# A change to a kernel

A Trainium2 kernel in Tile for eight cores. Each change is traced through the code before it is run; then its result is given, and at the end why.

## The inputs

From the reference program:

~~~python
kernel_name = 'mk_rec_standalone_d1_rec_r8_242de6'
_drawn_inputs = setup_float32
def setup_float32(seed: int=0):
    np.random.seed(seed)
    _w = jnp.asarray
    def _rec_inputs():
        import jax
        import jax.numpy as jnp
        _rk = jax.random.key(0)
        r_x = -0.000718957 + 1.00057 * jax.random.normal(jax.random.fold_in(_rk, 1), (512, 40, 32), jnp.float32)
        return r_x
    r_x = _rec_inputs()
    def _L0_rec_setup():
        import jax, jax.numpy as jnp
        import numpy as np
        B, F0, D = (256, 40, 32)
        LAYER0, LAYER1 = (128, 128)
        key = jax.random.key(0)
        k1, k2, k3 = jax.random.split(key, 3)
        x = jax.random.normal(k1, (B, F0, D), dtype=jnp.float32)
        W0 = jax.random.normal(k2, (F0, F0, LAYER0), dtype=jnp.float32) * 0.05
        b0 = jnp.zeros((LAYER0,), dtype=jnp.float32)
        W1 = jax.random.normal(k3, (F0, LAYER0 // 2, LAYER1), dtype=jnp.float32) * 0.05
        b1 = jnp.zeros((LAYER1,), dtype=jnp.float32)
        return {'x': x, 'W0': W0, 'b0': b0, 'W1': W1, 'b1': b1}
    _L0_rec_all = _L0_rec_setup()
    _L0_rec_in = {k: v for k, v in _L0_rec_all.items() if k in ('W0', 'b0', 'W1', 'b1')}
    del _L0_rec_all
    return {'r_x': r_x, 'L0_rec_W0': _L0_rec_in['W0'], 'L0_rec_b0': _L0_rec_in['b0'], 'L0_rec_W1': _L0_rec_in['W1'], 'L0_rec_b1': _L0_rec_in['b1']}
def setup_float32(seed=0):
    import zlib
    import numpy as np
    out = dict(_drawn_inputs(seed))
    spreads = {'L0_rec_b0': (0.0, 0.312), 'L0_rec_b1': (0.0, 0.1)}
    factors = {}
    for name, (base, spread) in spreads.items():
        noise = np.random.default_rng([zlib.crc32(name.encode()), seed]).standard_normal(out[name].shape)
        drawn = base * np.exp(spread * noise) if base else spread * noise
        out[name] = jnp.asarray(drawn.astype(out[name].dtype))
    for name, factor in factors.items():
        out[name] = (out[name] * factor).astype(out[name].dtype)
    return out
def setup_inputs():
    return {k: jnp.asarray(v).astype(jnp.bfloat16) for k, v in setup_float32(0).items()}
~~~

## The kernel

This version passes the check below.

~~~python
import numpy as np
import ml_dtypes
from concourse import bass, mybir
from concourse.kernels.custom_comms.mesh import tile_mesh_allgather_device
BF = mybir.dt.bfloat16
F32 = mybir.dt.float32
ACTF = mybir.ActivationFunctionType
ALU = mybir.AluOpType
AX = mybir.AxisListType
F, D, S = 40, 32, 128
NB = 64
NT0 = 8
KROWS = [128] * 5 + [120] * 3
CHUNKS = [16, 16, 16, 16]
def input_shard_spec():
    return {"r_x": (("core_a", "core_b", "hbm"), None, None)}
def _pairs():
    rows = {}
    for t, (i0, j0) in enumerate(((0, 8), (0, 24), (8, 16), (16, 24))):
        for p in range(128):
            rows[t, p] = (i0 + p // 16, j0 + p % 16)
    for p in range(128):
        h, q = divmod(p, 64)
        rows[4, p] = (8 + 16 * h + q // 8, 32 + q % 8)
    for g in range(3):
        for q in range(40):
            for u in range(3):
                if 3 * g + u < 8:
                    rows[5 + u, 40 * g + q] = (q, 8 * (q // 8) + 3 * g + u)
    assert len(rows) == 960
    return rows
def _consts():
    rows = _pairs()
    sel = np.zeros((128, NT0, 128), np.float32)
    cd = np.zeros((128, NT0, 56), np.float32)
    for (t, p), (i, j) in rows.items():
        for base in (0, 64):
            sel[base + i, t, p] = 1.0
            sel[base + j, t, p] = 1.0
        if i == j:
            cd[p, t, 16 + i] = 1.0
        else:
            cd[p, t, 16 + i] = -1.0
            cd[p, t, 16 + j] = -1.0
    for i in range(F):
        for base in (0, 64):
            sel[base + i, 7, 80 + i] = 1.0
    for p in range(64, 80):
        cd[p, 7, p - 64] = 1.0
    selh = np.zeros((128, 4, 128), np.float32)
    for p in range(128):
        for J in range(4):
            selh[4 * (p % 16) + J, J, p] = 1.0
    ident = np.eye(128, dtype=np.float32)
    bf = ml_dtypes.bfloat16
    return (sel.astype(bf).reshape(128, -1),
            np.concatenate([cd.reshape(128, -1), selh.reshape(128, -1), ident], 1).astype(bf))
def _ap(t, offset, dims):
    return bass.AP(tensor=t.tensor, offset=t.offset + offset, ap=[list(d) for d in dims])
def kernel(tc, ins, outs):
    nc = tc.nc
    x, w0, b0, w1, b1 = (ins[k][:] for k in ("r_x", "L0_rec_W0", "L0_rec_b0", "L0_rec_W1", "L0_rec_b1"))
    out = outs[0]
    c_sel, c_rest = _consts()
    d_sel = nc.inline_tensor(c_sel, name="c_sel")
    d_rest = nc.inline_tensor(c_rest, name="c_rest")
    R = S
    with (
        tc.sbuf_pool(name="const", bufs=1) as cp,
        tc.sbuf_pool(name="work", bufs=2) as wp,
        tc.tile_pool(name="scr", bufs=1, space=bass.MemoryType.DRAM) as dp,
        tc.psum_pool(name="ps_a", bufs=2) as pa,
        tc.psum_pool(name="ps_b", bufs=1) as pb,
        tc.psum_pool(name="ps_c", bufs=2) as pc,
    ):
        xd = [dp.tile([F, 512], BF, name=f"xd{c}") for c in range(4)]
        sel = cp.tile([128, NT0, 128], BF, name="sel")
        rest = cp.tile([128, NT0 * 56 + 512 + 128], BF, name="rest")
        cd = rest[:, 0:NT0 * 56].rearrange("p (t m) -> p t m", t=NT0)
        selh = rest[:, NT0 * 56:NT0 * 56 + 512].rearrange("p (j m) -> p j m", j=4)
        ident = rest[:, NT0 * 56 + 512:]
        xt = cp.tile([128, NB * D], BF, name="xt")
        wn = cp.tile([128, NT0, 128], BF, name="wn")
        wt = cp.tile([128, NT0, 128], BF, name="wt")
        v = cp.tile([128, NT0, 128], BF, name="v")
        w1s = cp.tile([128, 20, 128], BF, name="w1s")
        bias_b = cp.tile([128, 2], BF, name="bias_b")
        bias = cp.tile([128, 2], F32, name="bias")
        xa = cp.tile([128, 5, NB * D], BF, name="xa")
        ysum0 = cp.tile([128, NB], BF, name="ysum0")
        ysum1 = cp.tile([128, NB], BF, name="ysum1")
        mine = cp.tile([NB, 192], BF, name="mine")
        every = cp.tile([NB, 8, 192], BF, name="every")
        nc.scalar.dma_start(out=sel[:].rearrange("p t m -> p (t m)"), in_=d_sel[:, :])
        for base in (0, 64):
            nc.sync.dma_start(
                out=xt[base:base + F, :].rearrange("p (b d) -> p b d", d=D),
                in_=_ap(x, 0, [[D, F], [F * D, NB], [1, D]]))
        rw = lambda r: r * R
        for t, (i0, j0) in enumerate(((0, 8), (0, 24), (8, 16), (16, 24))):
            e = nc.sync if t < 3 else nc.scalar
            e.dma_start(out=wn[:, t, :], in_=_ap(w0, rw(40 * i0 + j0), [[rw(40), 8], [R, 16], [1, R]]))
            e.dma_start(out=wt[:, t, :], in_=_ap(w0, rw(40 * j0 + i0), [[R, 8], [rw(40), 16], [1, R]]))
        for h in range(2):
            i0 = 8 + 16 * h
            nc.gpsimd.dma_start(out=wn[64 * h:64 * h + 64, 4, :], in_=_ap(w0, rw(40 * i0 + 32), [[rw(40), 8], [R, 8], [1, R]]))
            nc.gpsimd.dma_start(out=wt[64 * h:64 * h + 64, 4, :], in_=_ap(w0, rw(40 * 32 + i0), [[R, 8], [rw(40), 8], [1, R]]))
        for g in range(3):
            k = 3 if g < 2 else 2
            nc.gpsimd.dma_start(out=v[40 * g:40 * g + 40, 5:5 + k, :], in_=_ap(w0, rw(3 * g), [[rw(328), 5], [rw(40), 8], [1, k * R]]))
        nc.scalar.dma_start(out=rest[:], in_=d_rest[:, :])
        with nc.allow_non_contiguous_dma(reason="biases"):
            nc.scalar.dma_start(out=bias_b[:, 0:1], in_=_ap(b0, 0, [[1, 128], [1, 1]]))
            nc.scalar.dma_start(out=bias_b[:, 1:2], in_=_ap(b1, 0, [[1, 128], [1, 1]]))
        nc.sync.dma_start(
            out=w1s[:].rearrange("p (i j) s -> p i (j s)", i=5),
            in_=_ap(w1, 0, [[4 * R, 128], [512 * R, 5], [1, 4 * R]]))
        for c in range(4):
            nc.sync.dma_start(
                out=xd[c][:].rearrange("i (b d) -> i b d", d=D),
                in_=_ap(x, c * 16 * F * D, [[D, F], [F * D, 16], [1, D]]))
            for i in range(5):
                nc.sync.dma_start(
                    out=xa[:, i, c * 512:(c + 1) * 512],
                    in_=xd[c][8 * i:8 * i + 8, None, :].to_broadcast([8, 16, 512]))
        nc.vector.tensor_copy(bias[:], bias_b[:])
        dps = pb.tile([128, 128], F32, name="dps", tag="misc")
        for t in range(5):
            nc.vector.tensor_add(v[:, t, :], wn[:, t, :], wt[:, t, :])
        for t in range(NT0):
            kk = KROWS[t] if t < 7 else 80
            nc.tensor.matmul(dps[64:120, :], lhsT=cd[0:kk, t, :], rhs=v[0:kk, t, :], start=t == 0, stop=t == NT0 - 1)
        nc.vector.tensor_copy(v[64:120, 7, :], dps[64:120, :])
        col = 0
        for c, nb in enumerate(CHUNKS):
            n = nb * D
            cs = slice(col, col + n)
            bs = slice(col // D, col // D + nb)
            col += n
            z = wp.tile([128, NT0, n], BF, name="z")
            for t0 in range(0, NT0, 2):
                k = min(2, NT0 - t0)
                sp = pa.tile([128, 2, 512], F32, name="sp", tag="sp")
                for q in range(k):
                    base = 64 * q
                    nc.tensor.matmul(sp[:, q, :n], lhsT=sel[base:base + F, t0 + q, :], rhs=xt[base:base + F, cs], start=True, stop=True)
                nc.scalar.activation(z[:, t0:t0 + k, :], sp[:, 0:k, :n], ACTF.Square)
            h0 = pb.tile([128, 512], F32, name="h0")
            for t in range(NT0):
                nc.tensor.matmul(h0[:, :n], lhsT=v[0:KROWS[t], t, :], rhs=z[0:KROWS[t], t, :], start=t == 0, stop=t == NT0 - 1)
            r0 = wp.tile([128, n], BF, name="r0")
            nc.scalar.activation(r0[:], h0[:, :n], ACTF.Relu, bias=bias[:, 0:1], scale=0.5)
            with nc.allow_low_precision("sums are accumulated in fp32 and rounded once"):
                nc.vector.tensor_reduce(ysum0[64:128, bs], r0[64:128, :].rearrange("p (b d) -> p b d", d=D), axis=AX.X, op=ALU.add)
            hr = wp.tile([128, 4, n], BF, name="hr")
            for J in range(0, 4, 2):
                sp = pa.tile([128, 2, 512], F32, name="sp", tag="sp")
                for q in range(2):
                    nc.tensor.matmul(sp[:, q, :n], lhsT=selh[0:64, J + q, :], rhs=r0[0:64, :], start=True, stop=True)
                nc.scalar.copy(hr[:, J:J + 2, :], sp[:, :, :n])
            h1 = pc.tile([128, 512], F32, name="h1")
            for i in range(5):
                z1 = wp.tile([128, 4, n], BF, name="z1", bufs=3)
                nc.vector.tensor_mul(z1[:], hr[:], xa[:, i, None, cs].to_broadcast([128, 4, n]))
                for J in range(4):
                    nc.tensor.matmul(h1[:, :n], lhsT=w1s[:, 4 * i + J, :], rhs=z1[:, J, :], start=(i, J) == (0, 0), stop=(i, J) == (4, 3))
            r1 = wp.tile([128, n], BF, name="r1")
            nc.scalar.activation(r1[:], h1[:, :n], ACTF.Relu, bias=bias[:, 1:2])
            with nc.allow_low_precision("sums are accumulated in fp32 and rounded once"):
                nc.vector.tensor_reduce(ysum1[:, bs], r1[:].rearrange("p (b d) -> p b d", d=D), axis=AX.X, op=ALU.add)
        yp = pb.tile([NB, 192], F32, name="yp", tag="misc")
        nc.tensor.matmul(yp[:, 0:64], lhsT=ysum0[64:128, :], rhs=ident[64:128, 64:128], start=True, stop=True)
        nc.tensor.matmul(yp[:, 64:192], lhsT=ysum1[:], rhs=ident[:, :], start=True, stop=True)
        nc.vector.tensor_copy(mine[:], yp[:])
        tile_mesh_allgather_device(tc, every[:], mine[:], "R p f -> S p R f", replica_groups=[list(range(8))])
        nc.sync.dma_start(out=out[:, :].rearrange("(r p) f -> p r f", r=8), in_=every[:])
~~~

## The check

Each version is built for the chip and then run in the instruction-level simulator with its race detector on. The run must end, and the outputs must be finite and agree with the reference within bounds. A version can fail by a data race, a semaphore race, a deadlock, NaN or inf, wrong values, a read of memory that it has not written, or a refusal by the build. The simulator fills memory that was never written with NaN and refuses most reads of bytes that still belong to an earlier tile. Tile gives a tile its slot at its first write; tiles of one tag take their slots in the order in which the code first writes them, while other ready work may be reordered; a deadlock over slots is found when the kernel is built.

## Change 1, to the kernel above

~~~diff
--- before.py
+++ after.py
@@ -1,52 +1,52 @@
+from contextlib import ExitStack
 import numpy as np
 import ml_dtypes
 from concourse import bass, mybir
-from concourse.kernels.custom_comms.mesh import tile_mesh_allgather_device
 BF = mybir.dt.bfloat16
 F32 = mybir.dt.float32
 ACTF = mybir.ActivationFunctionType
 ALU = mybir.AluOpType
 AX = mybir.AxisListType
-F, D, S = 40, 32, 128
+F, D, R = 40, 32, 128
 NB = 64
-NT0 = 8
-KROWS = [128] * 5 + [120] * 3
-CHUNKS = [16, 16, 16, 16]
+CHUNKS = [8, 16, 16, 16, 8]
+STARTS = [0, 8, 24, 40, 56]
+NT = 8
+KROWS = [128] * 7 + [112]
+GROUPS = [list(range(8, 40)), list(range(32)), list(range(32)), list(range(24, 40)) + list(range(8))]
+TILE_GROUP = [1, 3, 0, 2, 2, 1, 0, 3]
+RECTS = {0: (0, 8), 1: (0, 24), 2: (16, 24), 5: (8, 16)}
 def input_shard_spec():
     return {"r_x": (("core_a", "core_b", "hbm"), None, None)}
 def _pairs():
     rows = {}
-    for t, (i0, j0) in enumerate(((0, 8), (0, 24), (8, 16), (16, 24))):
+    for t, (i0, j0) in RECTS.items():
         for p in range(128):
             rows[t, p] = (i0 + p // 16, j0 + p % 16)
     for p in range(128):
         h, q = divmod(p, 64)
-        rows[4, p] = (8 + 16 * h + q // 8, 32 + q % 8)
-    for g in range(3):
-        for q in range(40):
-            for u in range(3):
-                if 3 * g + u < 8:
-                    rows[5 + u, 40 * g + q] = (q, 8 * (q // 8) + 3 * g + u)
-    assert len(rows) == 960
+        rows[6, p] = (8 + 16 * h + q // 8, 32 + q % 8)
+    for g in range(4):
+        for q in range(32):
+            for u in range(2):
+                rows[3 + u, 32 * g + q] = (q, 8 * (q // 8) + 2 * g + u)
+    for q in range(64):
+        rows[7, q] = (32 + q // 8, 32 + q % 8)
     return rows
 def _consts():
-    rows = _pairs()
-    sel = np.zeros((128, NT0, 128), np.float32)
-    cd = np.zeros((128, NT0, 56), np.float32)
-    for (t, p), (i, j) in rows.items():
-        for base in (0, 64):
-            sel[base + i, t, p] = 1.0
-            sel[base + j, t, p] = 1.0
+    sel = np.zeros((128, 2, 128), np.float32)
+    cd = np.zeros((128, NT, 48), np.float32)
+    dcol = lambda i: i if i < 32 else i + 8
+    for (t, p), (i, j) in _pairs().items():
+        g = TILE_GROUP[t]
+        s = TILE_GROUP[:t].count(g)
+        sel[32 * g + GROUPS[g].index(i), s, p] = 1.0
+        sel[32 * g + GROUPS[g].index(j), s, p] = 1.0
         if i == j:
-            cd[p, t, 16 + i] = 1.0
+            cd[p, t, dcol(i)] = 1.0
         else:
-            cd[p, t, 16 + i] = -1.0
-            cd[p, t, 16 + j] = -1.0
-    for i in range(F):
-        for base in (0, 64):
-            sel[base + i, 7, 80 + i] = 1.0
-    for p in range(64, 80):
-        cd[p, 7, p - 64] = 1.0
+            cd[p, t, dcol(i)] = -1.0
+            cd[p, t, dcol(j)] = -1.0
     selh = np.zeros((128, 4, 128), np.float32)
     for p in range(128):
         for J in range(4):
@@ -60,11 +60,15 @@
 def kernel(tc, ins, outs):
     nc = tc.nc
     x, w0, b0, w1, b1 = (ins[k][:] for k in ("r_x", "L0_rec_W0", "L0_rec_b0", "L0_rec_W1", "L0_rec_b1"))
-    out = outs[0]
+    out = outs[0][:, :].rearrange("(r p) f -> p r f", r=8)
     c_sel, c_rest = _consts()
     d_sel = nc.inline_tensor(c_sel, name="c_sel")
     d_rest = nc.inline_tensor(c_rest, name="c_rest")
-    R = S
+    NC = len(CHUNKS)
+    ncol = [nb * D for nb in CHUNKS]
+    colsl = [slice(s * D, (s + nb) * D) for s, nb in zip(STARTS, CHUNKS)]
+    bsl = [slice(s, s + nb) for s, nb in zip(STARTS, CHUNKS)]
+    rw = lambda r: r * R
     with (
         tc.sbuf_pool(name="const", bufs=1) as cp,
         tc.sbuf_pool(name="work", bufs=2) as wp,
@@ -72,105 +76,252 @@
         tc.psum_pool(name="ps_a", bufs=2) as pa,
         tc.psum_pool(name="ps_b", bufs=1) as pb,
         tc.psum_pool(name="ps_c", bufs=2) as pc,
+        ExitStack() as late,
     ):
-        xd = [dp.tile([F, 512], BF, name=f"xd{c}") for c in range(4)]
-        sel = cp.tile([128, NT0, 128], BF, name="sel")
-        rest = cp.tile([128, NT0 * 56 + 512 + 128], BF, name="rest")
-        cd = rest[:, 0:NT0 * 56].rearrange("p (t m) -> p t m", t=NT0)
-        selh = rest[:, NT0 * 56:NT0 * 56 + 512].rearrange("p (j m) -> p j m", j=4)
-        ident = rest[:, NT0 * 56 + 512:]
-        xt = cp.tile([128, NB * D], BF, name="xt")
-        wn = cp.tile([128, NT0, 128], BF, name="wn")
-        wt = cp.tile([128, NT0, 128], BF, name="wt")
-        v = cp.tile([128, NT0, 128], BF, name="v")
-        w1s = cp.tile([128, 20, 128], BF, name="w1s")
+        xd = [dp.tile([F, n], BF, name=f"xd{c}") for c, n in enumerate(ncol)]
+        hd = [dp.tile([64, n], BF, name=f"hd{c}") for c, n in enumerate(ncol)]
+        sel = cp.tile([128, 2, 128], BF, name="sel")
+        rest = cp.tile([128, NT * 48 + 512 + 128], BF, name="rest")
+        cd = rest[:, 0:NT * 48].rearrange("p (t m) -> p t m", t=NT)
+        selh = rest[:, NT * 48:NT * 48 + 512].rearrange("p (j m) -> p j m", j=4)
+        ident = rest[:, NT * 48 + 512:]
+        xt = [cp.tile([128, n], BF, name=f"xt{c}") for c, n in enumerate((256, 512, 1280))]
+        wn = cp.tile([128, NT, 128], BF, name="wn")
+        wt = cp.tile([128, NT, 128], BF, name="wt")
+        v = cp.tile([128, NT, 128], BF, name="v")
+        w1s = [cp.tile([128, 4, 128], BF, name=f"w1s{i}") for i in range(5)]
         bias_b = cp.tile([128, 2], BF, name="bias_b")
         bias = cp.tile([128, 2], F32, name="bias")
-        xa = cp.tile([128, 5, NB * D], BF, name="xa")
+        xa = [cp.tile([128, 5, n], BF, name=f"xa{c}") for c, n in enumerate(ncol)]
         ysum0 = cp.tile([128, NB], BF, name="ysum0")
         ysum1 = cp.tile([128, NB], BF, name="ysum1")
-        mine = cp.tile([NB, 192], BF, name="mine")
-        every = cp.tile([NB, 8, 192], BF, name="every")
-        nc.scalar.dma_start(out=sel[:].rearrange("p t m -> p (t m)"), in_=d_sel[:, :])
-        for base in (0, 64):
-            nc.sync.dma_start(
-                out=xt[base:base + F, :].rearrange("p (b d) -> p b d", d=D),
-                in_=_ap(x, 0, [[D, F], [F * D, NB], [1, D]]))
-        rw = lambda r: r * R
-        for t, (i0, j0) in enumerate(((0, 8), (0, 24), (8, 16), (16, 24))):
-            e = nc.sync if t < 3 else nc.scalar
-            e.dma_start(out=wn[:, t, :], in_=_ap(w0, rw(40 * i0 + j0), [[rw(40), 8], [R, 16], [1, R]]))
-            e.dma_start(out=wt[:, t, :], in_=_ap(w0, rw(40 * j0 + i0), [[R, 8], [rw(40), 16], [1, R]]))
-        for h in range(2):
+        junk = cp.tile([128, 512], BF, name="junk")
+        def xcols(c):
+            return (xt[c], slice(0, ncol[c])) if c < 2 else (xt[2], slice(colsl[c].start - 768, colsl[c].stop - 768))
+        late.enter_context(tc.manual_schedule())
+        def load_x(e, t, b_lo, nb, part, r0, nr):
+            e.dma_start(out=xt[t][part:part + nr, :].rearrange("p (b d) -> p b d", d=D),
+                        in_=_ap(x, b_lo * F * D + r0 * D, [[D, nr], [F * D, nb], [1, D]]))
+        def load_xd(e, c):
+            e.dma_start(out=xd[c][:].rearrange("i (b d) -> i b d", d=D),
+                        in_=_ap(x, STARTS[c] * F * D, [[D, F], [F * D, CHUNKS[c]], [1, D]]))
+        def load_xa(e, c):
+            e.dma_start(out=xa[c][:].rearrange("p i n -> p (i n)"),
+                        in_=xd[c][:].rearrange("(a i) n -> a (i n)", i=5)[:, None, :].to_broadcast([8, 16, 5 * ncol[c]]))
+        def rect(e, t, tr):
+            i0, j0 = RECTS[t]
+            if not tr:
+                e.dma_start(out=wn[:, t, :], in_=_ap(w0, rw(40 * i0 + j0), [[rw(40), 8], [R, 16], [1, R]]))
+            else:
+                e.dma_start(out=wt[:, t, :], in_=_ap(w0, rw(40 * j0 + i0), [[R, 8], [rw(40), 16], [1, R]]))
+        def half(e, h, tr):
             i0 = 8 + 16 * h
-            nc.gpsimd.dma_start(out=wn[64 * h:64 * h + 64, 4, :], in_=_ap(w0, rw(40 * i0 + 32), [[rw(40), 8], [R, 8], [1, R]]))
-            nc.gpsimd.dma_start(out=wt[64 * h:64 * h + 64, 4, :], in_=_ap(w0, rw(40 * 32 + i0), [[R, 8], [rw(40), 8], [1, R]]))
-        for g in range(3):
-            k = 3 if g < 2 else 2
-            nc.gpsimd.dma_start(out=v[40 * g:40 * g + 40, 5:5 + k, :], in_=_ap(w0, rw(3 * g), [[rw(328), 5], [rw(40), 8], [1, k * R]]))
-        nc.scalar.dma_start(out=rest[:], in_=d_rest[:, :])
+            ps = slice(64 * h, 64 * h + 64)
+            if not tr:
+                e.dma_start(out=wn[ps, 6, :], in_=_ap(w0, rw(40 * i0 + 32), [[rw(40), 8], [R, 8], [1, R]]))
+            else:
+                e.dma_start(out=wt[ps, 6, :], in_=_ap(w0, rw(40 * 32 + i0), [[R, 8], [rw(40), 8], [1, R]]))
+        def diag(e, g):
+            e.dma_start(out=v[32 * g:32 * g + 32, 3:5, :], in_=_ap(w0, rw(2 * g), [[rw(328), 4], [rw(40), 8], [1, 2 * R]]))
+        def load_w1(e, i):
+            e.dma_start(out=w1s[i][:].rearrange("p j s -> p (j s)"),
+                        in_=_ap(w1, rw(64 * i), [[rw(320), 8], [rw(4), 16], [1, 4 * R]]))
+        sp_, ac, po = nc.sync, nc.scalar, nc.gpsimd
+        nc.vector.memset(junk[:], 0.0)
+        load_x(sp_, 0, 0, 8, 64, 0, 32)
+        ac.dma_start(out=sel[:].rearrange("p t m -> p (t m)"), in_=d_sel[:, :])
+        rect(po, 0, 0)
+        rect(po, 0, 1)
+        load_x(sp_, 0, 0, 8, 0, 8, 32)
+        load_x(ac, 0, 0, 8, 96, 24, 16)
+        load_x(ac, 0, 0, 8, 112, 0, 8)
+        rect(po, 1, 0)
+        rect(po, 1, 1)
+        load_xd(sp_, 0)
+        rect(po, 2, 0)
+        rect(po, 2, 1)
+        diag(sp_, 0)
+        diag(sp_, 1)
+        diag(sp_, 2)
+        diag(sp_, 3)
+        rect(po, 5, 0)
+        rect(po, 5, 1)
+        half(sp_, 0, 0)
+        half(po, 0, 1)
+        half(sp_, 1, 0)
+        half(po, 1, 1)
+        sp_.dma_start(out=v[0:64, 7, :], in_=_ap(w0, rw(40 * 32 + 32), [[rw(40), 8], [R, 8], [1, R]]))
+        load_xa(sp_, 0)
+        po.dma_start(out=rest[:], in_=d_rest[:, :])
         with nc.allow_non_contiguous_dma(reason="biases"):
-            nc.scalar.dma_start(out=bias_b[:, 0:1], in_=_ap(b0, 0, [[1, 128], [1, 1]]))
-            nc.scalar.dma_start(out=bias_b[:, 1:2], in_=_ap(b1, 0, [[1, 128], [1, 1]]))
-        nc.sync.dma_start(
-            out=w1s[:].rearrange("p (i j) s -> p i (j s)", i=5),
-            in_=_ap(w1, 0, [[4 * R, 128], [512 * R, 5], [1, 4 * R]]))
-        for c in range(4):
-            nc.sync.dma_start(
-                out=xd[c][:].rearrange("i (b d) -> i b d", d=D),
-                in_=_ap(x, c * 16 * F * D, [[D, F], [F * D, 16], [1, D]]))
-            for i in range(5):
-                nc.sync.dma_start(
-                    out=xa[:, i, c * 512:(c + 1) * 512],
-                    in_=xd[c][8 * i:8 * i + 8, None, :].to_broadcast([8, 16, 512]))
-        nc.vector.tensor_copy(bias[:], bias_b[:])
-        dps = pb.tile([128, 128], F32, name="dps", tag="misc")
-        for t in range(5):
-            nc.vector.tensor_add(v[:, t, :], wn[:, t, :], wt[:, t, :])
-        for t in range(NT0):
-            kk = KROWS[t] if t < 7 else 80
-            nc.tensor.matmul(dps[64:120, :], lhsT=cd[0:kk, t, :], rhs=v[0:kk, t, :], start=t == 0, stop=t == NT0 - 1)
-        nc.vector.tensor_copy(v[64:120, 7, :], dps[64:120, :])
-        col = 0
-        for c, nb in enumerate(CHUNKS):
-            n = nb * D
-            cs = slice(col, col + n)
-            bs = slice(col // D, col // D + nb)
-            col += n
-            z = wp.tile([128, NT0, n], BF, name="z")
-            for t0 in range(0, NT0, 2):
-                k = min(2, NT0 - t0)
-                sp = pa.tile([128, 2, 512], F32, name="sp", tag="sp")
-                for q in range(k):
-                    base = 64 * q
-                    nc.tensor.matmul(sp[:, q, :n], lhsT=sel[base:base + F, t0 + q, :], rhs=xt[base:base + F, cs], start=True, stop=True)
-                nc.scalar.activation(z[:, t0:t0 + k, :], sp[:, 0:k, :n], ACTF.Square)
-            h0 = pb.tile([128, 512], F32, name="h0")
-            for t in range(NT0):
-                nc.tensor.matmul(h0[:, :n], lhsT=v[0:KROWS[t], t, :], rhs=z[0:KROWS[t], t, :], start=t == 0, stop=t == NT0 - 1)
-            r0 = wp.tile([128, n], BF, name="r0")
-            nc.scalar.activation(r0[:], h0[:, :n], ACTF.Relu, bias=bias[:, 0:1], scale=0.5)
-            with nc.allow_low_precision("sums are accumulated in fp32 and rounded once"):
-                nc.vector.tensor_reduce(ysum0[64:128, bs], r0[64:128, :].rearrange("p (b d) -> p b d", d=D), axis=AX.X, op=ALU.add)
-            hr = wp.tile([128, 4, n], BF, name="hr")
-            for J in range(0, 4, 2):
+            po.dma_start(out=bias_b[:, 0:1], in_=_ap(b0, 0, [[1, 128], [1, 1]]))
+        load_x(sp_, 1, 8, 16, 64, 0, 32)
+        load_x(sp_, 1, 8, 16, 0, 8, 32)
+        load_x(sp_, 1, 8, 16, 96, 24, 16)
+        load_x(sp_, 1, 8, 16, 112, 0, 8)
+        load_xd(po, 1)
+        load_w1(sp_, 0)
+        load_w1(sp_, 1)
+        load_w1(po, 2)
+        load_w1(po, 3)
+        load_w1(po, 4)
+        load_xa(sp_, 1)
+        with nc.allow_non_contiguous_dma(reason="biases"):
+            po.dma_start(out=bias_b[:, 1:2], in_=_ap(b1, 0, [[1, 128], [1, 1]]))
+        load_xd(po, 2)
+        load_x(sp_, 2, 24, 40, 64, 0, 32)
+        load_x(sp_, 2, 24, 40, 32, 0, 32)
+        load_x(sp_, 2, 24, 40, 0, 8, 32)
+        load_x(sp_, 2, 24, 40, 96, 24, 16)
+        load_x(sp_, 2, 24, 40, 112, 0, 8)
+        load_xd(po, 3)
+        load_xd(po, 4)
+        for c in (2, 3, 4):
+            load_xa(po, c)
+        z, r0, h0, h1, hr, sps = {}, {}, {}, {}, {}, {}
+        def sums(c, half_):
+            if half_ == 0:
+                z[c] = wp.tile([128, NT, ncol[c]], BF, name="z")
+            xs, cs = xcols(c)
+            for q in range(4):
+                t = 4 * half_ + q
+                if q % 2 == 0:
+                    sps[c, t // 2] = pa.tile([128, 2, 512], F32, name="sp", tag="sp")
+                g = TILE_GROUP[t]
+                k = len(GROUPS[g])
+                nc.tensor.matmul(sps[c, t // 2][:, t % 2, :ncol[c]], lhsT=sel[32 * g:32 * g + k, half_, :],
+                                 rhs=xs[32 * g:32 * g + k, cs], start=True, stop=True)
+        def squares(c, k, e):
+            src = sps[c, k][:, :, :ncol[c]]
+            dst = z[c][:, 2 * k:2 * k + 2, :]
+            if e is nc.scalar:
+                e.activation(dst, src, ACTF.Square)
+            else:
+                e.tensor_tensor(dst, src, src, op=ALU.mult)
+        def lone(c, e):
+            xs, cs = xcols(c)
+            if e is nc.scalar:
+                e.activation(z[c][64:112, 7, :], xs[64:112, cs], ACTF.Square)
+            else:
+                e.tensor_tensor(z[c][64:112, 7, :], xs[64:112, cs], xs[64:112, cs], op=ALU.mult)
+        def layer0(c):
+            h0[c] = pb.tile([128, 512], F32, name="h0", tag="h0")
+            for t in range(NT):
+                nc.tensor.matmul(h0[c][:, :ncol[c]], lhsT=v[0:KROWS[t], t, :], rhs=z[c][0:KROWS[t], t, :],
+                                 start=t == 0, stop=t == NT - 1)
+        def relu0(c):
+            r0[c] = wp.tile([128, ncol[c]], BF, name="r0")
+            nc.scalar.activation(r0[c][:], h0[c][:, :ncol[c]], ACTF.Relu, bias=bias[:, 0:1], scale=0.5)
+        def spread_pe(c):
+            hr[c] = wp.tile([128, 4, ncol[c]], BF, name="hr")
+            for k in range(2):
                 sp = pa.tile([128, 2, 512], F32, name="sp", tag="sp")
                 for q in range(2):
-                    nc.tensor.matmul(sp[:, q, :n], lhsT=selh[0:64, J + q, :], rhs=r0[0:64, :], start=True, stop=True)
-                nc.scalar.copy(hr[:, J:J + 2, :], sp[:, :, :n])
-            h1 = pc.tile([128, 512], F32, name="h1")
-            for i in range(5):
-                z1 = wp.tile([128, 4, n], BF, name="z1", bufs=3)
-                nc.vector.tensor_mul(z1[:], hr[:], xa[:, i, None, cs].to_broadcast([128, 4, n]))
-                for J in range(4):
-                    nc.tensor.matmul(h1[:, :n], lhsT=w1s[:, 4 * i + J, :], rhs=z1[:, J, :], start=(i, J) == (0, 0), stop=(i, J) == (4, 3))
-            r1 = wp.tile([128, n], BF, name="r1")
-            nc.scalar.activation(r1[:], h1[:, :n], ACTF.Relu, bias=bias[:, 1:2])
+                    nc.tensor.matmul(sp[:, q, :ncol[c]], lhsT=selh[0:64, 2 * k + q, :], rhs=r0[c][0:64, :], start=True, stop=True)
+                if k == 0:
+                    nc.vector.tensor_copy(hr[c][:, 0:2, :], sp[:, :, :ncol[c]])
+                else:
+                    nc.scalar.copy(hr[c][:, 2:4, :], sp[:, :, :ncol[c]])
+        def spread_dma(c):
+            hr[c] = wp.tile([128, 4, ncol[c]], BF, name="hr")
+            nc.sync.dma_start(out=hd[c][:], in_=r0[c][0:64, :])
+            nc.sync.dma_start(out=hr[c][:].rearrange("p j n -> p (j n)"),
+                              in_=hd[c][:].rearrange("(b j) n -> b (j n)", j=4)[None, :, :].to_broadcast([8, 16, 4 * ncol[c]]))
+        def reduce_d(dst, src):
             with nc.allow_low_precision("sums are accumulated in fp32 and rounded once"):
-                nc.vector.tensor_reduce(ysum1[:, bs], r1[:].rearrange("p (b d) -> p b d", d=D), axis=AX.X, op=ALU.add)
-        yp = pb.tile([NB, 192], F32, name="yp", tag="misc")
-        nc.tensor.matmul(yp[:, 0:64], lhsT=ysum0[64:128, :], rhs=ident[64:128, 64:128], start=True, stop=True)
-        nc.tensor.matmul(yp[:, 64:192], lhsT=ysum1[:], rhs=ident[:, :], start=True, stop=True)
-        nc.vector.tensor_copy(mine[:], yp[:])
-        tile_mesh_allgather_device(tc, every[:], mine[:], "R p f -> S p R f", replica_groups=[list(range(8))])
-        nc.sync.dma_start(out=out[:, :].rearrange("(r p) f -> p r f", r=8), in_=every[:])
+                nc.vector.tensor_reduce(dst, src.rearrange("p (b d) -> p b d", d=D), axis=AX.X, op=ALU.add)
+        def red0(c):
+            reduce_d(ysum0[64:128, bsl[c]], r0[c][64:128, :])
+        def layer1(c, i):
+            if i == 0:
+                h1[c] = pc.tile([128, 512], F32, name="h1")
+            n = ncol[c]
+            z1 = wp.tile([128, 4, n], BF, name="z1", bufs=4)
+            nc.vector.tensor_mul(z1[:], hr[c][:], xa[c][:, i, None, :].to_broadcast([128, 4, n]))
+            for J in range(4):
+                nc.tensor.matmul(h1[c][:, :n], lhsT=w1s[i][:, J, :], rhs=z1[:, J, :], start=(i, J) == (0, 0), stop=(i, J) == (4, 3))
+        def relu1(c):
+            r0[c, 1] = wp.tile([128, ncol[c]], BF, name="r1")
+            nc.scalar.activation(r0[c, 1][:], h1[c][:, :ncol[c]], ACTF.Relu, bias=bias[:, 1:2])
+        def red1(c):
+            reduce_d(ysum1[:, bsl[c]], r0[c, 1][:])
+        def send(lo, hi, k):
+            n = hi - lo
+            yp = pb.tile([n, 192], F32, name="yp", tag="misc")
+            nc.tensor.matmul(yp[:, 0:64], lhsT=ysum0[64:128, lo:hi], rhs=ident[64:128, 64:128], start=True, stop=True)
+            nc.tensor.matmul(yp[:, 64:192], lhsT=ysum1[:, lo:hi], rhs=ident[:, :], start=True, stop=True)
+            nc.vector.tensor_copy(mine[k][:], yp[:])
+            cc.remote_dma_broadcast_einops(every[k][:], mine[k][:], remote_sem=cc.sems[k], repeat="R p f -> S p R f")
+        def store(lo, hi, k):
+            cc.wait_inc(cc.sems[k], 16, acquire=[every[k][:]])
+            nc.sync.dma_start(out=out[lo:hi], in_=every[k][:])
+        warm = pb.tile([128, 512], F32, name="warm", tag="misc")
+        for _ in range(6):
+            nc.tensor.matmul(warm[:], lhsT=junk[:, 0:128], rhs=junk[:], start=True, stop=True)
+        dps = pb.tile([128, 128], F32, name="dps", tag="misc")
+        nc.scalar.activation(junk[:, 0:1], junk[:, 1:2], ACTF.Square)
+        nc.vector.tensor_copy(xt[0][32:64, :], xt[0][64:96, :])
+        for s in range(2):
+            sums(0, s)
+            squares(0, 2 * s, nc.scalar)
+            squares(0, 2 * s + 1, nc.vector)
+        lone(0, nc.scalar)
+        for t in (0, 1, 2, 5, 6):
+            nc.vector.tensor_add(v[:, t, :], wn[:, t, :], wt[:, t, :])
+        nc.vector.tensor_copy(xt[1][32:64, :], xt[1][64:96, :])
+        for t in range(NT):
+            kk = 64 if t == 7 else 128
+            nc.tensor.matmul(dps[64:112, :], lhsT=cd[0:kk, t, :], rhs=v[0:kk, t, :], start=t == 0, stop=t == NT - 1)
+        nc.vector.tensor_copy(v[64:112, 7, :], dps[64:112, :])
+        nc.vector.tensor_copy(bias[:, 0:1], bias_b[:, 0:1])
+        layer0(0)
+        relu0(0)
+        sums(1, 0)
+        squares(1, 0, nc.scalar)
+        squares(1, 1, nc.vector)
+        spread_pe(0)
+        sums(1, 1)
+        squares(1, 2, nc.scalar)
+        squares(1, 3, nc.scalar)
+        lone(1, nc.scalar)
+        nc.vector.tensor_copy(bias[:, 1:2], bias_b[:, 1:2])
+        for c in range(NC):
+            if c == 2:
+                every = [cp.tile([56, 8, 192], BF, name="every0"), cp.tile([8, 8, 192], BF, name="every1")]
+                mine = [cp.tile([56, 192], BF, name="mine0"), cp.tile([8, 192], BF, name="mine1")]
+                cc = late.enter_context(tc.collective(
+                    replica_groups=[list(range(8))], shared_outs=[e[:] for e in every], sems=2))
+            layer1(c, 0)
+            if c:
+                relu1(c - 1)
+            if c + 1 < NC:
+                layer0(c + 1)
+                relu0(c + 1)
+                (spread_pe if c == 0 else spread_dma)(c + 1)
+            layer1(c, 1)
+            if c:
+                red1(c - 1)
+            if c + 2 < NC:
+                sums(c + 2, 0)
+                squares(c + 2, 0, nc.scalar)
+                squares(c + 2, 1, nc.scalar)
+            layer1(c, 2)
+            if c + 2 < NC:
+                sums(c + 2, 1)
+                squares(c + 2, 2, nc.scalar)
+                squares(c + 2, 3, nc.scalar)
+                lone(c + 2, nc.scalar)
+            if c == NC - 1:
+                send(0, 56, 0)
+            layer1(c, 3)
+            if c == 0:
+                red0(0)
+            if c + 1 < NC:
+                red0(c + 1)
+            layer1(c, 4)
+            if c == NC - 1:
+                store(0, 56, 0)
+        relu1(NC - 1)
+        red1(NC - 1)
+        send(56, 64, 1)
+        store(56, 64, 1)
~~~

### Trace

1. The diff in order.
- Constants: `CHUNKS` 8,16,16,16,8 with `STARTS`; new `GROUPS`, `TILE_GROUP`, `RECTS`; `KROWS` ends in 112.
- `_pairs`, `_consts`: pair table regrouped, `sel` packed to [128,2,128], `cd` 48 columns wide.
- `kernel` head: slices per chunk; `xt`, `xa`, `w1s` split; `hd` DRAM tiles; `junk`; `manual_schedule`.
- Loads spread over sync, scalar and gpsimd.
- Helpers: `sums`, `squares`, `lone`, `layer0`, `relu0`, `spread_pe`, `spread_dma`, `layer1`, `relu1`, `send`, `store`; PSUM tags `sp`, `h0`, `misc`, `h1`.
- The gather becomes `tc.collective` with two semaphores, `mine[k]` and `every[k]`.

2. Does the pair table still cover every pair? Blocks of 8 features are A0 to A4. Tile 0 is A0×(A1,A2), tile 1 A0×(A3,A4), tile 2 A2×(A3,A4), tile 5 A1×(A2,A3), tile 6 A1×A4 and A3×A4. Tiles 3 and 4 hold A0 to A3 diagonally: q in 0..31, j=8*(q//8)+2g+u, and `diag` reads W0 row 328a+40b+2g+u, which equals 40q+j. Tile 7 rows 0..63 hold A4×A4. All are covered.

3. Do `sel` and the x rows agree? `TILE_GROUP` gives slots 0,0,0,0,1,1,1,1, and `half_` is 0 for t<4, else 1. Group 0 is features 8..39 at rows 0..31, groups 1 and 2 features 0..31 at rows 32 and 64, group 3 has 24 rows at 96..119. Tile 1 needs 0..7 and 24..39, which group 3 has; tile 6 needs 8..15, 24..31 and 32..39, which group 0 has. Row starts 0, 32, 64 and 96 are legal.

4. Are all x rows written before use? `load_x` fills rows 64..95, 0..31, 96..111 and 112..119. Rows 32..63 of `xt[0]` and `xt[1]` come from `nc.vector.tensor_copy(xt[0][32:64, :], xt[0][64:96, :])` and its twin before `sums(0, 0)` and `sums(1, 0)`; `xt[2]` gets them by DMA. Chunk 2 begins at column 768-768=0 and chunk 4 ends at 2048-768=1280. Closed.

5. The square correction: `lone` overwrites z rows 64..111 of tile 7 with squares of features 0..31 and 24..39. `dcol` sends feature 32 to column 40, so row 104, where x row 104 is feature 32. Rows 96..103 have zero `cd` columns. `sel` is assigned, so i==j gives x² and needs +1; with scale 0.5 the sum is right. `dps[64:112]` feeds `v[64:112, 7]`, and the tile 7 product uses kk=64, so it does not read the rows being made.

6. Layer 1 indices: partition p=16a+b. `xa` holds feature 5a+i, `hr` holds h=4b+J by either route, and `load_w1` reads row 320a+64i+4b+J=(5a+i)*64+h. They agree.

7. PSUM space: `sp` 2×2 banks, `misc` 1, `h0` 1, `h1` 2, in total 8. The two halves of `sp` are separate 2 KiB banks, so row tiles 32 and 96 of tiles 0 and 1 do not write one bank together. Reuse of an `sp` slot passes through the reader. The dps products span rows 0..127 and then 0..63, which overlap and keep TensorE order.

8. Could slots lock up? z[2] in trip c=0 needs z[0], whose last reader `layer0(0)` is earlier. r0[2] in trip 1 needs `red0(0)`, in trip 0. hr[c+1] needs hr[c-1], finished in trip c-1. h1[c+1] needs `relu1(c-1)`, in trip c. `warm` comes before `dps` under `misc`, and `yp` after. Every release precedes its successor, so no cycle appears.

9. Are the sums ready for `send(0, 56, 0)`? `red1(3)` runs in trip 4 after `layer1(4, 1)`, and `red0(3)` in trip 2. Batches 0..55 are complete. The last send follows `red1(4)`.

10. The collective: each send uses its own semaphore, own `mine[k]` and own `every[k]`, and `store` does `cc.wait_inc(cc.sems[k], 16, acquire=[every[k][:]])` before its DMA. How many increments the broadcast makes is not printed; nothing printed contradicts 16.

11. Are the new operands legal? `squares` on the vector engine does `e.tensor_tensor(dst, src, src, op=ALU.mult)` with `src = sps[c, k][:, :, :ncol[c]]`. `sps` comes from `pa`, a PSUM pool, so both tensor inputs lie in PSUM. The Trainium skill's PSUM page states that a VectorE instruction may take at most one tensor input from PSUM, and that with two the second is read as zeros without an error. Is an exemption possible because both inputs are the same region? The exemptions named there are pointer scalars and the match pairs; `tensor_tensor` with one region twice is neither.

12. Which data does it touch? `squares(0, 1, nc.vector)`, `squares(0, 3, nc.vector)` and `squares(1, 1, nc.vector)` run. For chunk 0 tiles 2, 3, 6 and 7 become products with zero; `lone(0, nc.scalar)` then restores only rows 64..111 of tile 7. For chunk 1 tiles 2 and 3 are lost. The `dps` correction still subtracts their square terms, so h0 for batches 0..23 lacks whole blocks of pairs. Those values are finite and reach `ysum0`, `ysum1` and the output. Other vector operands pass: `spread_pe` reads one PSUM input, `layer1` reads SBUF.

13. SBUF growth is a few tens of KiB per partition against roughly 208 KiB: z 16, z1 16, xa 20, hr 8, the rest small.

14. Weighing: indices, slots and ordering close. The remaining fault is the product of two PSUM inputs, met in chunk 0 on every schedule. By the stated behaviour no error is raised and the values are finite, so wrong values are the forecast. A refusal by the build is the alternative, and a simulator that multiplies both inputs faithfully would let the version pass.

Verdict before the run: it gives wrong values (chance of passing: 40 in 100).

### Result

The version was refused by the build.

~~~text
AssertionError: tensor_tensor: in0 and in1 cannot both be in PSUM; an instruction reads at most one non-scalar input from PSUM (copy one to SBUF first)
~~~

## Trying a fix

Step 11 already found this fault, and step 12 lists its three calls. The message's `in0` and `in1` are both `src`, the `sps[c, k]` view, in `e.tensor_tensor(dst, src, src, op=ALU.mult)`. The repair gives the vector engine an SBUF fp32 copy to square.

~~~diff
--- before.py
+++ after.py
@@ -198,5 +198,7 @@
                 e.activation(dst, src, ACTF.Square)
             else:
-                e.tensor_tensor(dst, src, src, op=ALU.mult)
+                sq = wp.tile([128, 2, ncol[c]], F32, name="sq")
+                e.tensor_copy(sq[:], src)
+                e.tensor_tensor(dst, sq[:], sq[:], op=ALU.mult)
         def lone(c, e):
             xs, cs = xcols(c)
~~~

The copy has one PSUM input and the product has none, so the refused form is gone, while fp32 keeps the sum unrounded until `z`. The tag `sq` adds 2 x 4 KiB per partition, well within space, and its only users follow each other on the vector engine. Since the build stopped early, the main risk is a second fault later, in the manual order or in the `tc.collective` part with its count of 16. Chance of passing: 77 in 100.

The patched version passed the check.

The run confirms that the build accepts the patched form and that the outputs agree with the reference in the simulator; the patched version was not run on a chip. It does not show how close the values lie to the bounds. The patch cures the fault and keeps the squares split between scalar and vector engines. It costs one added vector copy at each of three calls and 8 KiB per partition. No other printed place needs mending.

## Why change 1 failed

A VectorE instruction may take at most one tensor input from PSUM; the rule is on the Trainium skill's PSUM page, and here the build enforces it. Pointer scalars are exempt, but one region passed twice still makes two tensor inputs. Before the change these squares ran through `nc.scalar.activation(..., ACTF.Square)`, which takes one tensor input.

On a chip. The build refuses this version, so no program exists and nothing reaches a chip.

The trace in hindsight. Step 11 found the line and the rule, but step 14 drew the wrong outcome: "By the stated behaviour no error is raised and the values are finite, so wrong values are the forecast." The sentence that the second input is read as zeros describes the hardware; it was taken as what the build would do. The check lists "a refusal by the build" among the ways to fail, and the operand's pool is known when the call is built, so refusal should have ranked first. Step 12's lost tiles describe a program that was never made.

Step 10 left the count open, "nothing printed contradicts 16"; it is settled, since a `repeat=` push adds 2 from each of eight senders. Step 13's "a few tens of KiB" of growth is false: z, z1, xa and hr are totals, not growth. z1 adds 4 KiB through `bufs=4` instead of 3, the second `every` tile 3 KiB and `junk` 1 KiB, so the growth is about 7 KiB net of the smaller `sel`. The patched version keeps both places, and its `sq` tiles add 8 KiB more.

To carry over. When a change gives a VectorE instruction two tensor inputs, as in moving a square from a one-input activation to `tensor_tensor`, check which memory each input lies in. At most one may be in PSUM. A `tensor_tensor` with two PSUM inputs, even the same region twice, is refused when the kernel is built, so forecast the refusal before any wrong values.
